# A change to a kernel

A Trainium2 kernel in Tile for eight cores. Each change is traced through the code before it is run; then its result is given, and at the end why.

## The inputs

From the reference program:

~~~python
kernel_name = 'mk_adj_preln_d2_adj_r2_e0e623'
~~~

The reference program's inputs, by name, type and shape, before any split over the cores:

~~~text
x: bfloat16 [3327, 256]
adj: bfloat16 [3327, 3327]
L0_gnn_W_sa: bfloat16 [256, 256]
L0_gnn_a_sa: bfloat16 [1, 512]
L0_gnn_W_gcnb: bfloat16 [256, 256]
L0_gnn_b_gcnb: bfloat16 [256]
L0_gnn_Wa: bfloat16 [1, 512]
L0_gnn_ba: bfloat16 [1]
L0_gnn_Wb: bfloat16 [1, 512]
L0_gnn_bb: bfloat16 [1]
L1_gnn_weight: bfloat16 [256, 256]
L1_gnn_bias: bfloat16 [256]
L1_gnn_node_w: bfloat16 [256, 1]
L1_gnn_edge_w: bfloat16 [256, 256]
~~~

## The kernel

This version passes the check below.

~~~python
import concourse.bass as bass
from concourse import mybir
from concourse.masks import make_identity
BF = mybir.dt.bfloat16
F32 = mybir.dt.float32
ACT = mybir.ActivationFunctionType
ALU = mybir.AluOpType
AX = mybir.AxisListType
N = 3327
RL = 416
SL = 3328
BIG = 9.0e15
EPS = 1e-5
NR = [128, 128, 128, 32]
OFF = [0, 128, 256, 384]
def input_shard_spec():
    return {}
def kernel(tc, ins, outs):
    nc = tc.nc
    x, adj, out = ins["x"], ins["adj"], outs[0]
    W_sa, a_sa = ins["L0_gnn_W_sa"], ins["L0_gnn_a_sa"]
    W_g, b_g = ins["L0_gnn_W_gcnb"], ins["L0_gnn_b_gcnb"]
    Wa, ba, Wb, bb = ins["L0_gnn_Wa"], ins["L0_gnn_ba"], ins["L0_gnn_Wb"], ins["L0_gnn_bb"]
    W1, b1 = ins["L1_gnn_weight"], ins["L1_gnn_bias"]
    nw, Ew = ins["L1_gnn_node_w"], ins["L1_gnn_edge_w"]
    G = [list(range(8))]
    MM = nc.tensor.matmul
    V, A, P = nc.vector, nc.scalar, nc.gpsimd
    pid = nc.partition_id()
    base = nc.snap(pid * RL)
    with (
        tc.sbuf_pool(name="cst", bufs=1) as cst,
        tc.sbuf_pool(name="wk", bufs=2) as wk,
        tc.psum_pool(name="pb", bufs=2) as pb,
        tc.psum_pool(name="psm", bufs=4) as psm,
    ):
        def big():
            return pb.tile([128, 2, 512], F32, name="big", tag="big")
        def small(shape, dt):
            return psm.tile(shape, dt, name="small", tag="small")
        def sb(shape, dt, name, tag=None):
            return cst.tile(shape, dt, name=name, tag=tag or name)
        ms_scope = tc.manual_schedule(engines={mybir.EngineType.PE, mybir.EngineType.DVE, mybir.EngineType.Activation,
                                               mybir.EngineType.Pool, mybir.EngineType.SP})
        ms_scope.__enter__()
        xl = sb([128, 4, 256], BF, "xl")
        nc.sync.dma_start(out=xl[:, 0:3, :], in_=x[bass.ds(base, 384), :].rearrange("(b q) d -> q b d", b=3))
        qbase = nc.snap(pid * 415 + (pid * 6 + 6) // 7 + 384)
        nc.sync.dma_start(out=xl[0:32, 3, :], in_=x[bass.ds(qbase, 32), :])
        adjb = sb([128, 3, SL], BF, "adjb")
        adjq = sb([128, 832], BF, "adjq")
        def load_adj(b):
            nc.sync.dma_start(out=adjb[:, b, 0:N], in_=adj[bass.ds(base + 128 * b, 128), :])
        def load_adjq():
            for g in range(4):
                n = 832 if g < 3 else 831
                nc.sync.dma_start(out=adjq[32 * g:32 * g + 32, 0:n], in_=adj[bass.ds(qbase, 32), 832 * g:832 * g + n])
        wsx = sb([128, 2, 262], BF, "wsx")
        A.dma_start(out=wsx[:, :, 0:256], in_=W_sa[:, :].rearrange("(a p) k -> p a k", a=2))
        vrow = sb([12, 128], BF, "vrow")
        A.dma_start(out=vrow[8:12, :], in_=a_sa[0, :].rearrange("(r k) -> r k", k=128))
        A.dma_start(out=vrow[0:4, :], in_=Wa[0, :].rearrange("(r k) -> r k", k=128))
        A.dma_start(out=vrow[4:8, :], in_=Wb[0, :].rearrange("(r k) -> r k", k=128))
        wgx = sb([128, 2, 258], BF, "wgx")
        nc.sync.dma_start(out=wgx[:, :, 0:256], in_=W_g[:, :].rearrange("(a p) k -> p a k", a=2))
        load_adj(0)
        load_adj(1)
        bgr = sb([1, 258], BF, "bgr")
        ew = sb([128, 2, 256], BF, "ew")
        w1x = sb([128, 2, 258], BF, "w1x")
        b1b = sb([128, 256], BF, "b1b")
        def late_loads(src):
            V.tensor_copy(adjb[0:1, 2, 0:1], src)
            load_adj(2)
            load_adjq()
            nc.sync.dma_start(out=ew[:], in_=Ew[:, :].rearrange("(a p) k -> p a k", a=2))
            nc.sync.dma_start(out=w1x[:, :, 0:256], in_=W1[:, :].rearrange("(a p) k -> p a k", a=2))
            nc.sync.dma_start(out=w1x[:, :, 256:257], in_=nw[:, :].rearrange("(a p) o -> p a o", a=2))
            nc.sync.dma_start(out=b1b[:], in_=b1[:].unsqueeze(0).to_broadcast([128, 256]))
        sra = sb([128, 26], F32, "sra")
        ga = sb([128, 26, 258], BF, "ga")
        hda = sb([128, 26, 258], BF, "hda")
        h1Ta = sb([128, 24, 2, 128], BF, "h1Ta")
        h1Tq = sb([128, 8, 2, 32], BF, "h1Tq")
        supa = sb([128, 26, 258], BF, "supa")
        lga = sb([128, 26], F32, "lga")
        fin = sb([128, 24, 256], BF, "fin")
        finq = sb([32, 8, 256], BF, "finq")
        cc_scope = tc.collective(replica_groups=G, sems=24, shared_outs=[
            sra[:], ga[:], hda[:], h1Ta[:], h1Tq[:], supa[:, :, 0:256], lga[:], fin[:], finq[:]])
        cc = cc_scope.__enter__()
        free_sems = list(cc.sems)
        nhalf = sb([128, 4], F32, "nhalf")
        V.memset(nhalf[:], -0.5)
        scr = sb([128, 1], F32, "scr")
        A.activation(scr[:], nhalf[:, 0:1], ACT.Exp)
        ident = sb([128, 128], BF, "ident")
        make_identity(nc, ident[:])
        ones = sb([128, 512], BF, "ones")
        V.memset(ones[:], 1.0)
        V.memset(supa[:, :, 256:258], 1.0)
        onesf = sb([128, 128], F32, "onesf")
        V.memset(onesf[:], 1.0)
        identf = sb([128, 128], F32, "identf")
        V.tensor_copy(identf[:], ident[:])
        sel4 = sb([128, 32], F32, "sel4")
        V.tensor_reduce(sel4[:], ident[:].rearrange("p (g i) -> p i g", g=4), axis=AX.X, op=ALU.add)
        dupm = sb([128, 1], F32, "dupm")
        V.tensor_scalar(dupm[:], identf[:, 112:113], -1.0e30, None, op0=ALU.mult)
        pr = sb([128, 4, 6], F32, "pr")
        V.memset(pr[:], 0.0)
        lgl = sb([128, 4], F32, "lgl")
        V.memset(lgl[:], 0.0)
        P.dma_start(out=bgr[:, 0:256], in_=b_g[:].unsqueeze(0))
        P.dma_start(out=bgr[:, 256:257], in_=ba[:].unsqueeze(0))
        P.dma_start(out=bgr[:, 257:258], in_=bb[:].unsqueeze(0))
        def warm(n):
            jk = small([128, 512], F32)
            for i in range(n):
                MM(jk[:], lhsT=ones[:, 0:128], rhs=ones[:], start=True, stop=True)
        def send(pairs):
            s = free_sems.pop(0)
            inc = 0
            for dst, src, pat, sizes in pairs:
                inc += cc.remote_dma_broadcast_einops(dst, src, remote_sem=s, repeat=pat, **({"sizes": sizes} if sizes else {}))
            cc.wait_inc(s, inc, acquire=[d for d, _, _, _ in pairs])
        def send_rows(dst, src, b, w):
            if b < 3:
                send([(dst[:, 8 * b:8 * b + 8, 0:w], src[:, b, 0:w], "R q d -> S q R d", None)])
            else:
                send([(dst[:, 24:26, 0:w], src[0:32, 3, 0:w], "R (h p) d -> S (R p) h d", {"h": 2})])
        def send_cols(dst, src):
            send([(dst[:, 0:24].rearrange("q (b R) -> q b R", b=3), src[:, 0:3], "R q b -> S q b R", None),
                  (dst[:, 24:26], src[0:32, 3:4], "R (h p) o -> S (R p) (h o)", {"h": 2})])
        def norm_act(src, dst, b, nr, mv, rs):
            V.scalar_tensor_tensor(rs[:nr, 1:2], mv[:nr, 0:1], -1.0, rs[:nr, 0:1], op0=ALU.mult, op1=ALU.mult)
            A.activation(dst[:nr, b, :], src[:nr, b, :], ACT.Relu, bias=rs[:nr, 1:2], scale=rs[:nr, 0:1])
        def norm_dve(src, dst, b, nr, mv, rs):
            y = wk.tile([128, 256], BF, name="y", tag="y", bufs=2)
            V.tensor_scalar(y[:nr], src[:nr, b, :], mv[:nr, 0:1], rs[:nr, 0:1], op0=ALU.subtract, op1=ALU.mult)
            V.tensor_scalar(dst[:nr, b, :], y[:nr], 0.0, None, op0=ALU.max)
        h0l = sb([128, 4, 256], BF, "h0l")
        h0T = sb([128, 2, RL], BF, "h0T")
        ss = sb([128, 4, 2], F32, "ss")
        nsr = sb([128, 4], F32, "nsr")
        DC = sb([128, 4, 2], F32, "DC")
        gl = sb([128, 4, 258], BF, "gl")
        hdl = sb([128, 4, 258], BF, "hdl")
        vcol = sb([128, 12], BF, "vcol")
        wsT = sb([128, 2, 256], BF, "wsT")
        urep = sb([128, 2, 2, 128], BF, "urep")
        warm(4)
        tw = small([128, 2, 2, 128], BF)
        for kc in range(2):
            for a in range(2):
                nc.tensor.transpose(tw[:, kc, a, :], wsx[:, a, 128 * kc:128 * kc + 128], ident[:])
        A.copy(wsT[:], tw[:].rearrange("p k a d -> p k (a d)"))
        warm(2)
        vt = small([128, 12], BF)
        nc.tensor.transpose(vt[:], vrow[:], ident[0:12, 0:12])
        warm(2)
        mv0 = sb([128, 4, 2], F32, "mv0")
        rs0 = sb([128, 4, 2], F32, "rs0")
        s0 = sb([128, 4, 6], F32, "s0")
        def bn(b):
            V.bn_stats(s0[:NR[b], b, :], xl[:NR[b], b, :])
        def ag(b):
            V.bn_aggr(mv0[:NR[b], b, :], s0[:NR[b], b, :])
        def ep(b):
            V.tensor_scalar(rs0[:NR[b], b, 1:2], mv0[:NR[b], b, 1:2], EPS, None, op0=ALU.add)
            P.tensor_tensor(rs0[:NR[b], b, 0:1], rs0[:NR[b], b, 1:2], nhalf[:NR[b], 0:1], op=ALU.pow)
        bn(0)
        bn(1)
        ag(0)
        bn(2)
        ep(0)
        ag(1)
        bn(3)
        ep(1)
        ag(2)
        V.tensor_copy(vcol[:], vt[:])
        ep(2)
        ag(3)
        norm_act(xl, h0l, 0, 128, mv0[:, 0, :], rs0[:, 0, :])
        ep(3)
        up = small([128, 2, 2], F32)
        for a in range(2):
            for kc in range(2):
                MM(up[:, a, :], lhsT=wsT[:, kc, 128 * a:128 * a + 128],
                   rhs=vcol[:, 8:12].rearrange("p (s k) -> p k s", k=2)[:, kc, :], start=(kc == 0), stop=(kc == 1))
        warm(4)
        norm_dve(xl, h0l, 1, 128, mv0[:, 1, :], rs0[:, 1, :])
        def turn_h0(b, eng):
            o, nr = OFF[b], NR[b]
            tp = small([128, 2, 128], BF)
            for a in range(2):
                nc.tensor.transpose(tp[:, a, :nr], h0l[:nr, b, 128 * a:128 * a + 128], ident[:nr, :nr])
            (V.tensor_copy if eng is V else A.copy)(h0T[:, :, o:o + nr], tp[:, :, :nr])
        turn_h0(0, A)
        uv = wsx[:, :, 256:260].rearrange("p a (s t) -> p a s t", t=2)
        V.tensor_copy(uv[:, :, :, 0], up[:])
        vv = vcol[:, 0:8].rearrange("p (w i a) -> p a i w", w=2, i=2)
        norm_act(xl, h0l, 2, 128, mv0[:, 2, :], rs0[:, 2, :])
        V.tensor_tensor(uv[:, :, :, 1], up[:], uv[:, :, :, 0], op=ALU.subtract)
        V.tensor_copy(wsx[:, :, 260:262], vv[:, :, 1, :])
        V.tensor_copy(wgx[:, :, 256:258], vv[:, :, 0, :])
        turn_h0(1, V)
        norm_dve(xl, h0l, 3, 32, mv0[:, 3, :], rs0[:, 3, :])
        P.tensor_copy(urep[:], wsx[:, :, 256:258].unsqueeze(3).to_broadcast([128, 2, 2, 128]))
        p1, p2 = {}, {}
        def project(b, w):
            o, nr = OFF[b], NR[b]
            t, n, p = ((wsx, 262, p1), (wgx, 258, p2))[w]
            for a in range(2):
                MM(p[b][:nr, 0:n], lhsT=h0T[:, a, o:o + nr], rhs=t[:, a, :], start=(a == 0), stop=(a == 1))
        for b in range(2):
            pp = big()
            p1[b], p2[b] = pp[:, 0, :], pp[:, 1, :]
        project(0, 0)
        project(1, 0)
        turn_h0(2, A)
        turn_h0(3, V)
        p1[2] = small([128, 512], F32)
        p1[3] = small([128, 512], F32)
        project(2, 0)
        project(3, 0)
        project(0, 1)
        project(1, 1)
        for b in range(4):
            V.tensor_copy(pr[:NR[b], b, :], p1[b][:NR[b], 256:262])
        prv = pr[:, :, 0:4].rearrange("p b (s t) -> p b s t", t=2)
        V.tensor_tensor(ss[:], prv[:, :, :, 0], prv[:, :, :, 1], op=ALU.add)
        V.tensor_scalar(nsr[:], ss[:, :, 1], -0.99, None, op0=ALU.mult)
        send_cols(sra, nsr)
        A.activation(DC[:], ss[:], ACT.Exp, scale=-0.01)
        def hd(b, eng):
            nr = NR[b]
            if eng is V:
                V.tensor_scalar(hdl[:nr, b, 0:256], p1[b][:nr, 0:256], DC[:nr, b, 1:2], None, op0=ALU.mult)
            else:
                A.activation(hdl[:nr, b, 0:256], p1[b][:nr, 0:256], ACT.Copy, scale=DC[:nr, b, 1:2])
        def g_out(b, eng):
            (V.tensor_copy if eng is V else A.copy)(gl[:NR[b], b, :], p2[b][:NR[b], 0:258])
            send_rows(ga, gl, b, 258)
        g_out(0, V)
        hd(0, A)
        g_out(1, A)
        slp = small([128, RL], F32)
        for k in range(4):
            MM(slp[:], lhsT=urep[:, k % 2, k // 2, :], rhs=h0T[:, k % 2, :], start=(k == 0), stop=(k == 3))
        slb = sb([128, RL], F32, "slb")
        A.copy(slb[:], slp[:])
        adjT = sb([128, 26, RL], BF, "adjT")
        qc = sb([128, 3, 256], BF, "qc")
        def evac(eng, dst, src):
            (V.tensor_copy if eng is V else A.copy)(dst, src)
        def chunk_group(dst, pick, o, n, eng):
            c0 = 8 * n
            w = min(8, 26 - c0)
            tp = small([128, 8, 128], BF)
            for c in range(c0, c0 + w):
                nc.tensor.transpose(tp[:, c - c0, :], pick(c), ident[:])
            evac(eng, dst[:, c0:c0 + w, o:o + 128], tp[:, :w, :])
        def quad_repeat(src, E_):
            qx = wk.tile([128, 2, 4, 32], BF, name="qx", tag="qx")
            E_.tensor_copy(qx[:], src[:, 384:448].rearrange("p (h k) -> p h k", h=2).unsqueeze(2).to_broadcast([128, 2, 4, 32]))
            return qx
        def quad_transposes(dst, src, qx, eng):
            tp = small([128, 8, 128], BF)
            for e in range(2):
                for b in range(3):
                    nc.tensor.transpose(tp[:, 3 * e + b, :], src[:, 448 * e + 128 * b:448 * e + 128 * b + 128], ident[:])
            for h in range(2):
                nc.tensor.transpose(tp[:, 6 + h, :], qx[:, h].rearrange("p g k -> p (g k)"), ident[:])
            for e in range(2):
                evac(eng, dst[:, 0:24, 384:416].rearrange("p (b g e) i -> p e b g i", b=3, e=2)[:, e],
                              tp[:, 3 * e:3 * e + 3, :].rearrange("p b (g i) -> p b g i", g=4))
            for g in range(4):
                V.tensor_copy(dst[32 * g:32 * g + 32, 24:26, 384:416], tp[32 * g:32 * g + 32, 6:8, 32 * g:32 * g + 32])
        def gather_quads(b, E_):
            av = adjb[:, b, 0:2912].rearrange("p (R i) -> p R i", R=7)
            qv = qc[:, b, :].rearrange("p (h R k) -> p h R k", h=2, R=8)
            E_.tensor_copy(qv[:, :, 0:7, :], av[:, :, 384:416].rearrange("p R (h k) -> p h R k", h=2))
            E_.tensor_copy(qv[:, :, 7, :], adjb[:, b, 3295:3327].rearrange("p (h k) -> p h k", h=2))
            E_.memset(qc[:, b, 112:113], 0.0)
        def adj_group(b, n, eng):
            def pick(c):
                if c < 24:
                    o = (c % 8) * RL + 128 * (c // 8)
                    return adjb[:, b, o:o + 128]
                return qc[:, b, 128 * (c - 24):128 * (c - 24) + 128]
            chunk_group(adjT, pick, OFF[b], n, eng)
        def mask_in_place(ap):
            P.tensor_scalar(ap, ap, BIG, -BIG, op0=ALU.mult, op1=ALU.add)
        adjr = sb([128, 832], BF, "adjr")
        def gather_adjq(E_):
            for e in range(2):
                E_.tensor_copy(adjr[:, 448 * e:448 * e + 384], adjq[:, RL * e:RL * e + 384])
            rv = adjr[:, 384:448].rearrange("p (h e k) -> p h e k", h=2, e=2)
            for e in range(2):
                n = 128 if e == 0 else 96
                E_.tensor_copy(rv[:n, :, e, :], adjq[:n, RL * e + 384:RL * e + 416].rearrange("p (h k) -> p h k", h=2))
            E_.tensor_copy(rv[96:128, :, 1, :], adjq[96:128, 799:831].rearrange("p (h k) -> p h k", h=2))
            E_.memset(adjr[96:128, 400:401], 0.0)
        E = sb([128, 26, RL], BF, "E", tag="E")
        def exps(c0, c1):
            for c in range(c0, c1):
                A.activation(E[:, c, :], slb[:], ACT.Exp, bias=sra[:, c:c + 1], scale=-0.99)
        def mins(lo, hi, cs):
            for c0 in cs:
                c1 = min(26, c0 + 4)
                V.tensor_tensor(E[:, c0:c1, lo:hi], E[:, c0:c1, lo:hi], adjT[:, c0:c1, lo:hi], op=ALU.min)
        def rows_agg(acc, lhs, rhs, bs, w, c0=0, c1=26):
            for c in range(c0, c1):
                for n, b in enumerate(bs):
                    MM(acc[n][:, 0:w], lhsT=lhs[:, c, OFF[b]:OFF[b] + 128], rhs=rhs[:, c, 0:w], start=(c == 0), stop=False if w == 258 else (c == 25))
        def quad_agg(lhs, rhs, w):
            qp = small([128, 258], F32)
            for c in range(26):
                g = c % 4
                MM(qp[32 * g:32 * g + 32, 0:w], lhsT=lhs[:, c, 384:416], rhs=rhs[:, c, 0:w], start=(c < 4), stop=(c >= 22),
                   tile_position=(0, 32 * g), skip_group_check=True)
            qs = wk.tile([128, 258], F32, name="qs", tag="qs")
            A.copy(qs[:, 0:w], qp[:, 0:w])
            return qs
        xh = sb([128, 4, 256], F32, "xh")
        t1 = sb([128, 4, 256], F32, "t1")
        cga = sb([128, 4], F32, "cga")
        def gates(b, pt):
            nr = NR[b]
            gt = wk.tile([128, 2], F32, name="gt", tag="gt", bufs=4)
            V.tensor_tensor(gt[:nr], pt[:nr, 256:258], pr[:nr, b, 4:6], op=ALU.add)
            A.activation(gt[:nr], gt[:nr], ACT.Tanh, scale=0.5)
            yield
            V.tensor_scalar(gt[:nr], gt[:nr], 0.5, 0.5, op0=ALU.mult, op1=ALU.add)
            yield
            V.tensor_tensor(cga[:nr, b:b + 1], gt[:nr, 0:1], DC[:nr, b, 0:1], op=ALU.mult)
            if b < 2:
                V.tensor_scalar(t1[:nr, b, :], pt[:nr, 0:256], gt[:nr, 1:2], None, op0=ALU.mult)
            else:
                A.activation(t1[:nr, b, :], pt[:nr, 0:256], ACT.Copy, scale=gt[:nr, 1:2])
            yield
        x1 = sb([128, 4, 256], F32, "x1")
        xb = xh
        h1l = sb([128, 4, 256], BF, "h1l")
        h1T = sb([128, 4, 2, 128], BF, "h1T")
        supl = sb([128, 4, 256], BF, "supl")
        qT = sb([128, 2, RL], BF, "qT")
        Mhl = sb([128, 2, 2, 256], BF, "Mhl")
        def tail(b, px):
            nr = NR[b]
            cs = wk.tile([128, 2], F32, name="cs", tag="cs", bufs=4)
            V.tensor_scalar(cs[:nr, 0:1], px[:nr, 256:257], DC[:nr, b, 0:1], 1e-5, op0=ALU.mult, op1=ALU.add)
            yield
            V.reciprocal(cs[:nr, 0:1], cs[:nr, 0:1])
            yield
            V.tensor_tensor(cs[:nr, 1:2], cs[:nr, 0:1], cga[:nr, b:b + 1], op=ALU.mult)
            yield
            z = t1[:, b, :]
            V.scalar_tensor_tensor(z[:nr], px[:nr, 0:256], cs[:nr, 1:2], t1[:nr, b, :], op0=ALU.mult, op1=ALU.add)
            A.activation(z[:nr], z[:nr], ACT.Tanh, scale=0.5)
            yield
            V.scalar_tensor_tensor(x1[:nr, b, :], z[:nr], 0.5, xh[:nr, b, :], op0=ALU.mult, op1=ALU.add)
            yield
            st = wk.tile([128, 6], F32, name="st", tag="st", bufs=4)
            V.bn_stats(st[:nr], x1[:nr, b, :])
            yield
            mv = wk.tile([128, 2], F32, name="mv", tag="mv", bufs=4)
            V.bn_aggr(mv[:nr], st[:nr])
            yield
            rs = wk.tile([128, 2], F32, name="rs", tag="rs", bufs=4)
            V.tensor_scalar(rs[:nr, 1:2], mv[:nr, 1:2], EPS, None, op0=ALU.add)
            P.tensor_tensor(rs[:nr, 0:1], rs[:nr, 1:2], nhalf[:nr, 0:1], op=ALU.pow)
            yield
            norm_act(x1, h1l, b, nr, mv, rs)
            yield
            tp = small([128, 2, 128], BF)
            for a in range(2):
                nc.tensor.transpose(tp[:, a, :nr], h1l[:nr, b, 128 * a:128 * a + 128], ident[:nr, :nr])
            V.tensor_copy(h1T[:, b, :, :nr], tp[:, :, :nr])
            if b < 3:
                send([(h1Ta[:, 8 * b:8 * b + 8, :, :], h1T[:, b, :, :], "R p a f -> S p R a f", None)])
            else:
                send([(h1Tq[:], h1T[:, 3, :, 0:32], "R p a f -> S p R a f", None)])
            P.tensor_tensor(xb[:nr, b, :], x1[:nr, b, :], b1b[:nr], op=ALU.add)
            yield
        def step(n, *gens):
            for _ in range(n):
                for g in gens:
                    next(g)
        def sup_of(b):
            nr = NR[b]
            sp = small([128, 257], F32)
            for a in range(2):
                MM(sp[:nr, :], lhsT=h1T[:, b, a, :nr], rhs=w1x[:, a, 0:257], start=(a == 0), stop=(a == 1))
            A.copy(supl[:nr, b, :], sp[:nr, 0:256])
            A.copy(lgl[:nr, b:b + 1], sp[:nr, 256:257])
        def sup_send(b):
            send_rows(supa, supl, b, 256)
        def q_of(b, eng):
            nr, o = NR[b], OFF[b]
            qp = small([128, 2, 128], F32)
            for a1 in range(2):
                for k in range(4):
                    MM(qp[:, a1, :nr], lhsT=Mhl[:, k // 2, k % 2, 128 * a1:128 * a1 + 128], rhs=h1T[:, b, k % 2, :nr], start=(k == 0), stop=(k == 3))
            evac(eng, qT[:, :, o:o + nr], qp[:, :, :nr])
        ems = {}
        mxs = {}
        TAG = {0: "ga", 1: "hda", 2: "adjT"}
        def em_of(b):
            if b not in ems:
                full = {0: [128, 26, 129], 1: [128, 26, 129], 2: [128, 26, 208]}[b]
                t = sb(full, F32, "em%d" % b, tag=TAG[b])
                ems[b] = t[:].rearrange("p c k -> p (c k)")
                mxs[b] = wk.tile([128, 7], F32, name="mx", tag="mx", bufs=3)
                V.memset(mxs[b][:], -3.0e38)
            return ems[b]
        def scores_gen(b, kb, halves=True):
            em, mx = em_of(b), mxs[b]
            o = OFF[b]
            ep = big()
            if kb < 3:
                for h in range(2):
                    for a in range(2):
                        MM(ep[:, h, :].rearrange("p (R q) -> p R q", R=4), lhsT=qT[:, a, o:o + 128],
                           rhs=h1Ta[:, 8 * kb + 4 * h:8 * kb + 4 * h + 4, a, :], start=(a == 0), stop=(a == 1))
                yield
                av = adjb[:, b, :].rearrange("p (R i) -> p R i", R=8)[:, :, 128 * kb:128 * kb + 128]
                for h0, h1 in (((0, 1), (1, 2)) if halves else ((0, 2),)):
                    V.tensor_tensor_reduce(
                        em[:, 1024 * kb + 512 * h0:1024 * kb + 512 * h1].rearrange("p (R q) -> p R q", q=128),
                        ep[:, h0:h1, :].rearrange("p h (R q) -> p (h R) q", R=4), av[:, 4 * h0:4 * h1],
                        scale=1.0, scalar=-3.0e38, op0=ALU.add, op1=ALU.max, accum_out=mx[:, 2 * kb + h0:2 * kb + h0 + 1])
                    yield
            else:
                for h in range(2):
                    for a in range(2):
                        MM(ep[:, 0, 128 * h:128 * h + 128].rearrange("p (R k) -> p R k", R=8), lhsT=qT[:, a, o:o + 128],
                           rhs=h1Tq[:, :, a, 16 * h:16 * h + 16], start=(a == 0), stop=(a == 1))
                V.tensor_tensor_reduce(em[:, 3072:3328], ep[:, 0, 0:256], qc[:, b, :],
                                       scale=1.0, scalar=-3.0e38, op0=ALU.add, op1=ALU.max, accum_out=mx[:, 6:7])
        def scores(b, kb):
            for _ in scores_gen(b, kb, False):
                pass
        def neg_max(src, nr):
            nm = wk.tile([128, 1], F32, name="nm", tag="nm", bufs=4)
            V.tensor_scalar(nm[:nr], src, -1.0, 0.5 * BIG, op0=ALU.mult, op1=ALU.min)
            return nm
        pT = None
        ps = {}
        def probs(b):
            m = wk.tile([128, 1], F32, name="m", tag="m", bufs=4)
            V.tensor_reduce(m[:], mxs[b][:], axis=AX.X, op=ALU.max)
            nm = neg_max(m[:], 128)
            p = wk.tile([128, SL], BF, name="p", tag="p")
            for lo, hi in ((0, 1024), (1024, 2048), (2048, 3328)):
                A.activation(p[:, lo:hi], ems[b][:, lo:hi], ACT.Exp, bias=nm[:])
            ps[b] = p
        def turn(b, n, eng):
            chunk_group(pT, lambda c: ps[b][:, 128 * c:128 * c + 128], OFF[b], n, eng)
        emq = sb([128, 832], F32, "emq")
        mxq = sb([128, 2], F32, "mxq")
        pq = sb([128, 832], BF, "pq")
        def quad_scores():
            ep = big()
            for g in range(4):
                r = slice(32 * g, 32 * g + 32)
                kw = dict(tile_position=(0, 32 * g), skip_group_check=True)
                for e in range(2):
                    for a in range(2):
                        MM(ep[r, e, 0:384].rearrange("p (b q) -> p b q", b=3), lhsT=qT[:, a, 384:416],
                           rhs=h1Ta[:, :, a, :].rearrange("p (b R) q -> p b R q", b=3)[:, :, 2 * g + e, :], start=(a == 0), stop=(a == 1), **kw)
                for h in range(2):
                    for a in range(2):
                        MM(ep[r, 0, 384 + 32 * h:416 + 32 * h].rearrange("p (e k) -> p e k", e=2), lhsT=qT[:, a, 384:416],
                           rhs=h1Tq[:, 2 * g:2 * g + 2, a, 16 * h:16 * h + 16], start=(a == 0), stop=(a == 1), **kw)
            for n, (lo, hi) in enumerate(((0, 448), (448, 832))):
                V.tensor_tensor_reduce(emq[:, lo:hi], ep[:, n, 0:hi - lo], adjr[:, lo:hi], scale=1.0, scalar=-3.0e38,
                                       op0=ALU.add, op1=ALU.max, accum_out=mxq[:, n:n + 1])
            m = wk.tile([128, 1], F32, name="m", tag="m", bufs=4)
            V.tensor_reduce(m[:], mxq[:], axis=AX.X, op=ALU.max)
            yield
            mt = small([1, 128], F32)
            nc.tensor.transpose(mt[:], m[:], identf[:])
            mg = wk.tile([1, 32], F32, name="mg", tag="mg")
            V.tensor_reduce(mg[:], mt[:].rearrange("o (g i) -> o i g", g=4), axis=AX.X, op=ALU.max)
            mr = wk.tile([1, 4, 32], F32, name="mr", tag="mr")
            V.tensor_copy(mr[:], mg[:].unsqueeze(1).to_broadcast([1, 4, 32]))
            yield
            mb = small([128, 1], F32)
            MM(mb[:], lhsT=mr[:].rearrange("o g i -> o (g i)"), rhs=onesf[0:1, 0:1], start=True, stop=True)
            nm = neg_max(mb[:], 128)
            yield
            A.activation(pq[:], emq[:], ACT.Exp, bias=nm[:])
            yield
        natz = sb([128, 4], F32, "natz")
        def node_softmax():
            V.tensor_tensor(lga[:, 24:25], lga[:, 24:25], dupm[:], op=ALU.add)
            m = wk.tile([128, 1], F32, name="m", tag="m", bufs=4)
            V.tensor_reduce(m[:], lga[:], axis=AX.X, op=ALU.max)
            yield
            mt = small([1, 128], F32)
            nc.tensor.transpose(mt[:], m[:], identf[:])
            m1 = wk.tile([1, 1], F32, name="m1", tag="m1")
            V.tensor_reduce(m1[:], mt[:], axis=AX.X, op=ALU.max)
            yield
            mb = small([128, 1], F32)
            MM(mb[:], lhsT=onesf[0:1, :], rhs=m1[:], start=True, stop=True)
            nm = wk.tile([128, 1], F32, name="nm", tag="nm", bufs=4)
            V.tensor_scalar(nm[:], mb[:], -1.0, None, op0=ALU.mult)
            yield
            ex = wk.tile([128, 26], F32, name="ex", tag="ex")
            zs = wk.tile([128, 1], F32, name="zs", tag="zs")
            A.activation(ex[:], lga[:], ACT.Exp, bias=nm[:], accum_out=zs[:])
            A.activation(natz[:], lgl[:], ACT.Exp, bias=nm[:])
            yield
            zp = small([128, 1], F32)
            MM(zp[:], lhsT=onesf[:], rhs=zs[:], start=True, stop=True)
            rz = wk.tile([128, 1], F32, name="rz", tag="rz")
            V.reciprocal(rz[:], zp[:])
            V.tensor_scalar(natz[:], natz[:], rz[:], None, op0=ALU.mult)
            yield
        of = sb([128, 4, 256], BF, "of")
        def finish(b, po):
            nr = NR[b]
            f = wk.tile([128, 2], F32, name="f", tag="f", bufs=4)
            V.tensor_scalar(f[:nr, 0:1], po[:nr, 256:257], 1e-30, None, op0=ALU.max)
            V.reciprocal(f[:nr, 0:1], f[:nr, 0:1])
            V.tensor_tensor(f[:nr, 1:2], f[:nr, 0:1], natz[:nr, b:b + 1], op=ALU.mult)
            V.scalar_tensor_tensor(of[:nr, b, :], po[:nr, 0:256], f[:nr, 1:2], xb[:nr, b, :], op0=ALU.mult, op1=ALU.add)
            if b < 3:
                send([(fin[:, 8 * b:8 * b + 8, :], of[:, b, :], "R q d -> S q R d", None)])
                nc.sync.dma_start(out=out[0:2912, :].rearrange("(R i) d -> i R d", R=7)[128 * b:128 * b + 128], in_=fin[:, 8 * b:8 * b + 7, :])
                nc.sync.dma_start(out=out[2912 + 128 * b:2912 + 128 * b + 128, :], in_=fin[:, 8 * b + 7, :])
            else:
                send([(finq[:], of[0:32, 3, :], "R q d -> S q R d", None)])
                nc.sync.dma_start(out=out[0:2912, :].rearrange("(R i) d -> i R d", R=7)[384:416], in_=finq[:, 0:7, :])
                nc.sync.dma_start(out=out[3296:3327, :], in_=finq[1:32, 7, :])
        pos = {}
        def out_agg(b, c0=0, c1=26):
            if b not in pos:
                pos[b] = small([128, 258], F32)
            for c in range(c0, c1):
                MM(pos[b][:, 0:257], lhsT=pT[:, c, OFF[b]:OFF[b] + 128], rhs=supa[:, c, 0:257], start=(c == 0), stop=(c == 25))
        def combine(qs, w):
            cp = small([128, 258], F32)
            MM(cp[0:32, 0:w], lhsT=sel4[:], rhs=qs[:, 0:w], start=True, stop=(w == 257))
            return cp
        def load_m():
            tp = small([128, 2, 2, 128], BF)
            for kc in range(2):
                for a in range(2):
                    nc.tensor.transpose(tp[:, kc, a, :], ew[:, a, 128 * kc:128 * kc + 128], ident[:])
            A.copy(ewT[:], tp[:].rearrange("p k a d -> p k (a d)"))
            yield
            for a in range(2):
                mp = small([128, 256], F32)
                for kc in range(2):
                    MM(mp[:], lhsT=ewT[:, kc, 128 * a:128 * a + 128], rhs=ewT[:, kc, :], start=(kc == 0), stop=(kc == 1))
                A.copy(Mhl[:, 0, a, :], mp[:])
                V.tensor_tensor(Mhl[:, 1, a, :], mp[:], Mhl[:, 0, a, :], op=ALU.subtract)
            yield
        ewT = sb([128, 2, 256], BF, "ewT")
        def masks(b):
            mask_in_place(adjb[:, b, 0:4 * RL])
            mask_in_place(adjb[:, b, 4 * RL:N])
            mask_in_place(qc[:, b, :])
        adj_group(0, 0, V)
        pp = big()
        p2[2], p2[3] = pp[:, 0, :], pp[:, 1, :]
        project(2, 1)
        project(3, 1)
        hd(1, A)
        hd(2, A)
        hd(3, A)
        g_out(2, V)
        g_out(3, A)
        V.tensor_copy(hdl[:, :, 256:258], DC[:, :, 1:2].to_broadcast([128, 4, 2]))
        for b in range(4):
            send_rows(hda, hdl, b, 258)
        adj_group(1, 0, V)
        adj_group(0, 1, V)
        adj_group(1, 1, V)
        exps(0, 16)
        tacc = big()
        tac = [tacc[:, 0, :], tacc[:, 1, :]]
        rows_agg(tac, adjT, ga, (0, 1), 258, 0, 8)
        adj_group(0, 2, V)
        adj_group(1, 2, V)
        gather_quads(0, V)
        gather_quads(1, V)
        rows_agg(tac, adjT, ga, (0, 1), 258, 8, 16)
        adj_group(0, 3, V)
        adj_group(1, 3, V)
        late_loads(E[0:1, 6, 0:1])
        exps(16, 26)
        rows_agg(tac, adjT, ga, (0, 1), 258, 16, 26)
        for n in range(2):
            MM(tacc[:, n, 0:258], lhsT=ones[0:1, 0:128], rhs=bgr[:], start=False, stop=True)
        for b in range(4):
            P.tensor_scalar(xh[:NR[b], b, :], xl[:NR[b], b, :], 1.0, 0.5, op0=ALU.mult, op1=ALU.add)
        masks(0)
        masks(1)
        gather_quads(2, P)
        gather_adjq(P)
        qx = quad_repeat(adjr, P)
        mins(0, 256, range(0, 26, 4))
        xacc = big()
        xac = [xacc[:, 0, :], xacc[:, 1, :]]
        rows_agg(xac, E, hda, (0, 1), 257, 0, 16)
        adj_group(2, 0, V)
        adj_group(2, 1, V)
        rows_agg(xac, E, hda, (0, 1), 257, 16, 18)
        g0, g1 = gates(0, tac[0]), gates(1, tac[1])
        step(1, g0, g1)
        quad_transposes(adjT, adjr, qx, V)
        adj_group(2, 3, V)
        step(2, g0, g1)
        rows_agg(xac, E, hda, (0, 1), 257, 18, 22)
        adj_group(2, 2, A)
        lm = load_m()
        next(lm)
        rows_agg(xac, E, hda, (0, 1), 257, 22, 26)
        mq = iter(range(0, 26, 4))
        def more_mins(n):
            mins(256, 416, [c for _, c in zip(range(n), mq)])
        more_mins(3)
        masks(2)
        mask_in_place(adjr[:])
        t0, t1_ = tail(0, xac[0]), tail(1, xac[1])
        step(4, t0, t1_)
        more_mins(1)
        ta2 = small([128, 258], F32)
        rows_agg([ta2], adjT, ga, (2,), 258)
        MM(ta2[:, 0:258], lhsT=ones[0:1, 0:128], rhs=bgr[:], start=False, stop=True)
        step(4, t0, t1_)
        tq = quad_agg(adjT, ga, 258)
        more_mins(2)
        step(1, t0, t1_)
        more_mins(1)
        next(lm)
        xa2 = small([128, 258], F32)
        rows_agg([xa2], E, hda, (2,), 257, 0, 4)
        step(1, t0, t1_)
        g2 = gates(2, ta2)
        step(1, g2)
        rows_agg([xa2], E, hda, (2,), 257, 4, 10)
        tq = combine(tq, 258)
        MM(tq[0:32, 0:258], lhsT=ones[0:1, 0:32], rhs=bgr[:], start=False, stop=True)
        g3 = gates(3, tq)
        step(1, g3)
        step(2, g2, g3)
        rows_agg([xa2], E, hda, (2,), 257, 10, 26)
        t2 = tail(2, xa2)
        xq = quad_agg(E, hda, 257)
        step(4, t2)
        q_of(0, A)
        xq = combine(xq, 257)
        q_of(1, A)
        tl = tail(3, xq)
        step(1, tl)
        step(1, t2)
        step(1, tl)
        step(1, t2)
        step(1, tl)
        step(2, t2)
        step(1, tl)
        step(1, t2)
        step(2, tl)
        pT = sb([128, 26, RL], BF, "pT", tag="E")
        sup_of(0)
        sup_of(1)
        sg = scores_gen(0, 0)
        step(1, sg)
        step(1, t2)
        step(2, tl)
        sup_send(0)
        step(1, sg)
        step(1, tl)
        step(1, sg)
        step(1, tl)
        sup_send(1)
        scores(0, 1)
        q_of(2, A)
        scores(1, 0)
        q_of(3, A)
        sup_of(2)
        sup_of(3)
        sup_send(2)
        sup_send(3)
        send_cols(lga, lgl)
        scores(0, 3)
        scores(0, 2)
        probs(0)
        scores(1, 1)
        scores(1, 3)
        scores(1, 2)
        probs(1)
        turn(0, 0, V)
        scores(2, 0)
        turn(0, 1, V)
        scores(2, 1)
        turn(0, 2, V)
        turn(0, 3, V)
        scores(2, 3)
        out_agg(0, 0, 8)
        scores(2, 2)
        probs(2)
        nsm = node_softmax()
        next(nsm)
        qg = quad_scores()
        next(qg)
        out_agg(0, 8, 16)
        next(nsm)
        next(qg)
        turn(1, 0, V)
        next(nsm)
        next(nsm)
        out_agg(0, 16, 26)
        next(qg)
        next(nsm)
        next(qg)
        turn(1, 1, V)
        finish(0, pos[0])
        turn(1, 2, V)
        turn(1, 3, V)
        out_agg(1, 0, 13)
        turn(2, 0, V)
        turn(2, 1, V)
        out_agg(1, 13, 26)
        turn(2, 2, V)
        turn(2, 3, V)
        finish(1, pos[1])
        qx = quad_repeat(pq, V)
        out_agg(2, 0, 13)
        quad_transposes(pT, pq, qx, A)
        out_agg(2, 13, 26)
        finish(2, pos[2])
        finish(3, combine(quad_agg(pT, supa, 257), 257))
        cc_scope.__exit__(None, None, None)
        ms_scope.__exit__(None, None, None)
~~~

## The check

Each version is built for the chip and then run in the instruction-level simulator with its race detector on. The run must end, and the outputs must be finite and agree with the reference within bounds. A version can fail by a data race, a semaphore race, a deadlock, NaN or inf, wrong values, a read of memory that it has not written, or a refusal by the build. The simulator fills memory that was never written with NaN and refuses most reads of bytes that still belong to an earlier tile. Tile gives a tile its slot at its first write; tiles of one tag take their slots in the order in which the code first writes them, while other ready work may be reordered; a deadlock over slots is found when the kernel is built.

## Change 1, to the kernel above

~~~diff
--- before.py
+++ after.py
@@ -61,19 +61,19 @@
         A.dma_start(out=vrow[8:12, :], in_=a_sa[0, :].rearrange("(r k) -> r k", k=128))
         A.dma_start(out=vrow[0:4, :], in_=Wa[0, :].rearrange("(r k) -> r k", k=128))
         A.dma_start(out=vrow[4:8, :], in_=Wb[0, :].rearrange("(r k) -> r k", k=128))
+        ew = sb([128, 2, 256], BF, "ew")
+        A.dma_start(out=ew[:], in_=Ew[:, :].rearrange("(a p) k -> p a k", a=2))
         wgx = sb([128, 2, 258], BF, "wgx")
         nc.sync.dma_start(out=wgx[:, :, 0:256], in_=W_g[:, :].rearrange("(a p) k -> p a k", a=2))
         load_adj(0)
         load_adj(1)
         bgr = sb([1, 258], BF, "bgr")
-        ew = sb([128, 2, 256], BF, "ew")
         w1x = sb([128, 2, 258], BF, "w1x")
         b1b = sb([128, 256], BF, "b1b")
         def late_loads(src):
             V.tensor_copy(adjb[0:1, 2, 0:1], src)
             load_adj(2)
             load_adjq()
-            nc.sync.dma_start(out=ew[:], in_=Ew[:, :].rearrange("(a p) k -> p a k", a=2))
             nc.sync.dma_start(out=w1x[:, :, 0:256], in_=W1[:, :].rearrange("(a p) k -> p a k", a=2))
             nc.sync.dma_start(out=w1x[:, :, 256:257], in_=nw[:, :].rearrange("(a p) o -> p a o", a=2))
             nc.sync.dma_start(out=b1b[:], in_=b1[:].unsqueeze(0).to_broadcast([128, 256]))
@@ -149,6 +149,24 @@
         vcol = sb([128, 12], BF, "vcol")
         wsT = sb([128, 2, 256], BF, "wsT")
         urep = sb([128, 2, 2, 128], BF, "urep")
+        ewT = sb([128, 2, 256], BF, "ewT")
+        Mhl = sb([128, 2, 2, 256], BF, "Mhl")
+        def load_m():
+            tp = small([128, 2, 2, 128], BF)
+            for kc in range(2):
+                for a in range(2):
+                    nc.tensor.transpose(tp[:, kc, a, :], ew[:, a, 128 * kc:128 * kc + 128], ident[:])
+            A.copy(ewT[:], tp[:].rearrange("p k a d -> p k (a d)"))
+            yield
+            mp = small([128, 2, 256], F32)
+            for a in range(2):
+                for kc in range(2):
+                    MM(mp[:, a, :], lhsT=ewT[:, kc, 128 * a:128 * a + 128], rhs=ewT[:, kc, :], start=(kc == 0), stop=(kc == 1))
+            yield
+            A.copy(Mhl[:, 0], mp[:])
+            yield
+            V.tensor_tensor(Mhl[:, 1], mp[:], Mhl[:, 0], op=ALU.subtract)
+            yield
         warm(4)
         tw = small([128, 2, 2, 128], BF)
         for kc in range(2):
@@ -158,7 +176,9 @@
         warm(2)
         vt = small([128, 12], BF)
         nc.tensor.transpose(vt[:], vrow[:], ident[0:12, 0:12])
-        warm(2)
+        lm = load_m()
+        next(lm)
+        warm(1)
         mv0 = sb([128, 4, 2], F32, "mv0")
         rs0 = sb([128, 4, 2], F32, "rs0")
         s0 = sb([128, 4, 6], F32, "s0")
@@ -188,7 +208,8 @@
             for kc in range(2):
                 MM(up[:, a, :], lhsT=wsT[:, kc, 128 * a:128 * a + 128],
                    rhs=vcol[:, 8:12].rearrange("p (s k) -> p k s", k=2)[:, kc, :], start=(kc == 0), stop=(kc == 1))
-        warm(4)
+        next(lm)
+        warm(2)
         norm_dve(xl, h0l, 1, 128, mv0[:, 1, :], rs0[:, 1, :])
         def turn_h0(b, eng):
             o, nr = OFF[b], NR[b]
@@ -216,23 +237,29 @@
         for b in range(2):
             pp = big()
             p1[b], p2[b] = pp[:, 0, :], pp[:, 1, :]
+        def keep(b):
+            V.tensor_copy(pr[:NR[b], b, :], p1[b][:NR[b], 256:262])
         project(0, 0)
         project(1, 0)
         turn_h0(2, A)
         turn_h0(3, V)
+        keep(0)
+        keep(1)
+        next(lm)
         p1[2] = small([128, 512], F32)
         p1[3] = small([128, 512], F32)
         project(2, 0)
         project(3, 0)
+        keep(2)
+        keep(3)
         project(0, 1)
         project(1, 1)
-        for b in range(4):
-            V.tensor_copy(pr[:NR[b], b, :], p1[b][:NR[b], 256:262])
         prv = pr[:, :, 0:4].rearrange("p b (s t) -> p b s t", t=2)
         V.tensor_tensor(ss[:], prv[:, :, :, 0], prv[:, :, :, 1], op=ALU.add)
         V.tensor_scalar(nsr[:], ss[:, :, 1], -0.99, None, op0=ALU.mult)
         send_cols(sra, nsr)
         A.activation(DC[:], ss[:], ACT.Exp, scale=-0.01)
+        next(lm)
         def hd(b, eng):
             nr = NR[b]
             if eng is V:
@@ -346,7 +373,6 @@
         h1T = sb([128, 4, 2, 128], BF, "h1T")
         supl = sb([128, 4, 256], BF, "supl")
         qT = sb([128, 2, RL], BF, "qT")
-        Mhl = sb([128, 2, 2, 256], BF, "Mhl")
         def tail(b, px):
             nr = NR[b]
             cs = wk.tile([128, 2], F32, name="cs", tag="cs", bufs=4)
@@ -546,21 +572,6 @@
             cp = small([128, 258], F32)
             MM(cp[0:32, 0:w], lhsT=sel4[:], rhs=qs[:, 0:w], start=True, stop=(w == 257))
             return cp
-        def load_m():
-            tp = small([128, 2, 2, 128], BF)
-            for kc in range(2):
-                for a in range(2):
-                    nc.tensor.transpose(tp[:, kc, a, :], ew[:, a, 128 * kc:128 * kc + 128], ident[:])
-            A.copy(ewT[:], tp[:].rearrange("p k a d -> p k (a d)"))
-            yield
-            for a in range(2):
-                mp = small([128, 256], F32)
-                for kc in range(2):
-                    MM(mp[:], lhsT=ewT[:, kc, 128 * a:128 * a + 128], rhs=ewT[:, kc, :], start=(kc == 0), stop=(kc == 1))
-                A.copy(Mhl[:, 0, a, :], mp[:])
-                V.tensor_tensor(Mhl[:, 1, a, :], mp[:], Mhl[:, 0, a, :], op=ALU.subtract)
-            yield
-        ewT = sb([128, 2, 256], BF, "ewT")
         def masks(b):
             mask_in_place(adjb[:, b, 0:4 * RL])
             mask_in_place(adjb[:, b, 4 * RL:N])
@@ -618,8 +629,6 @@
         step(2, g0, g1)
         rows_agg(xac, E, hda, (0, 1), 257, 18, 22)
         adj_group(2, 2, A)
-        lm = load_m()
-        next(lm)
         rows_agg(xac, E, hda, (0, 1), 257, 22, 26)
         mq = iter(range(0, 26, 4))
         def more_mins(n):
@@ -638,7 +647,6 @@
         more_mins(2)
         step(1, t0, t1_)
         more_mins(1)
-        next(lm)
         xa2 = small([128, 258], F32)
         rows_agg([xa2], E, hda, (2,), 257, 0, 4)
         step(1, t0, t1_)
@@ -658,69 +666,73 @@
         xq = combine(xq, 257)
         q_of(1, A)
         tl = tail(3, xq)
+        step(1, t2)
         step(1, tl)
         step(1, t2)
         step(1, tl)
         step(1, t2)
         step(1, tl)
-        step(2, t2)
+        step(1, t2)
+        step(1, tl)
+        pT = sb([128, 26, RL], BF, "pT", tag="E")
+        step(1, t2)
+        step(1, tl)
+        sup_of(0)
+        sg = scores_gen(0, 0)
+        step(1, sg)
         step(1, tl)
         step(1, t2)
         step(2, tl)
-        pT = sb([128, 26, RL], BF, "pT", tag="E")
-        sup_of(0)
         sup_of(1)
-        sg = scores_gen(0, 0)
-        step(1, sg)
-        step(1, t2)
-        step(2, tl)
         sup_send(0)
+        sg2 = scores_gen(0, 1)
+        step(1, sg2)
         step(1, sg)
         step(1, tl)
         step(1, sg)
+        q_of(2, A)
         step(1, tl)
         sup_send(1)
-        scores(0, 1)
-        q_of(2, A)
+        step(2, sg2)
         scores(1, 0)
         q_of(3, A)
+        scores(0, 2)
+        scores(0, 3)
+        probs(0)
+        scores(1, 1)
         sup_of(2)
         sup_of(3)
+        send_cols(lga, lgl)
         sup_send(2)
         sup_send(3)
-        send_cols(lga, lgl)
-        scores(0, 3)
-        scores(0, 2)
-        probs(0)
-        scores(1, 1)
         scores(1, 3)
         scores(1, 2)
         probs(1)
+        nsm = node_softmax()
+        next(nsm)
         turn(0, 0, V)
         scores(2, 0)
+        next(nsm)
         turn(0, 1, V)
         scores(2, 1)
+        next(nsm)
         turn(0, 2, V)
         turn(0, 3, V)
+        next(nsm)
+        out_agg(0, 0, 8)
         scores(2, 3)
-        out_agg(0, 0, 8)
+        next(nsm)
         scores(2, 2)
         probs(2)
-        nsm = node_softmax()
-        next(nsm)
+        out_agg(0, 8, 20)
         qg = quad_scores()
         next(qg)
-        out_agg(0, 8, 16)
-        next(nsm)
-        next(qg)
         turn(1, 0, V)
-        next(nsm)
-        next(nsm)
-        out_agg(0, 16, 26)
-        next(qg)
-        next(nsm)
         next(qg)
         turn(1, 1, V)
+        out_agg(0, 20, 26)
+        next(qg)
+        next(qg)
         finish(0, pos[0])
         turn(1, 2, V)
         turn(1, 3, V)
~~~

### Trace

1. The diff, in order.
 - `ew` is loaded by `A.dma_start` at the start instead of by SP inside `late_loads`.
 - `ewT`, `Mhl` and `load_m` move up. `mp` becomes one small tile `[128, 2, 256]` F32, and the generator now has four yields.
 - Two `next(lm)` calls go in early, and two warm counts shrink.
 - `keep(b)` splits the four `pr` copies; a third and a fourth `next(lm)` follow.
 - The later `Mhl`, `load_m`, `ewT` and `next(lm)` lines go.
 - The closing schedule is reordered: `t2`/`tl` steps, `sg2`, `q_of(2)`, `scores(0, 2)`, `send_cols(lga, lgl)`, `nsm`, `qg` and the `out_agg` splits.

2. Names and first reads. `ew` is written by its DMA on the ACT queue before `nc.tensor.transpose(tp[:, kc, a, :], ew[...], ident[:])`. Tile generates the completion wait, and `ident` comes from `make_identity` before that. `ewT` is written by `A.copy` in the first `next(lm)` and read by the matmuls in the second. `Mhl[:, 0]` is written in the third, `Mhl[:, 1]` in the fourth, and the first reader is `q_of(0, A)` much later. The same tiles exist in the `cst` pool with the same shapes, so SBUF does not grow.

3. Is `mp` legal? 2 × 256 × 4 = 2048 bytes, exactly one bank. The group a=0 closes before a=1 starts. The Trainium skill's PSUM page states that `first_mm` clears bits over the bank and leaves the data, so the finished a=0 half survives a=1's start. `V.tensor_tensor(Mhl[:, 1], mp[:], Mhl[:, 0], ...)` has one PSUM input and one SBUF input, within that page's limit of one PSUM tensor. ACT reads `mp` first, and the VectorE read depends on ACT's result, so the two do not meet in the bank.

4. Could the longer life of `mp` lock the small tag (4 slots)? Small tiles in order: jk, tw, jk, vt, lm tp, jk, up, mp, jk, turn0, turn1, turn2, turn3, p1[2], p1[3], slp, adj tiles. With strict rotation, turn2 would need `mp`'s slot. Its release would come from a VectorE subtract that stands after `keep(2)`, and `keep(2)` needs PE work after turn2, which would be a cycle.

5. Strict rotation does not fit the printed kernel, though. There `pos[0]` is open while nsm's mt, qg's mt, turn(1, 0) and nsm's mb follow, and mb is the fourth tile after it. `out_agg(0, 16, 26)` comes on PE after mb, so rotation would already have locked that passing version. Slots are therefore taken from the free ones, and the count of live tiles decides.

6. Live count near the front. After the second `next(lm)`: up, mp, then warm's jk, then turn0's tp make four; vt was released by `V.tensor_copy(vcol[:], vt[:])`, tw and lm's tp by ACT copies. up ends at the `uv[:, :, :, 1]` subtract, before turn1. turn1, turn2 and turn3 then live beside mp only. Next come mp, p1[2], p1[3] (three) and slp (four). The first adj tile needs either mp, freed by the fourth `next(lm)`, or slp, freed by `A.copy(slb[:], slp[:])`. Neither waits on that adj tile. Four slots suffice.

7. Does `keep` collide with PE? `keep(0)` reads bank `pp[:, 0, :]`, while `project(0, 1)` writes `pp[:, 1, :]`, another bank. p1[2] and p1[3] are separate small banks. `pr` is zeroed beforehand, and `keep(3)` writes 32 rows as the loop did. All four copies precede `ss`.

8. Do the generators run the right number of times? `tail` yields ten times. t2: 4, then 5, 6, 7, 8, 9, 10. tl: 1, 2, 3, 4, 5, 6, then 7 and 8, then 9, 10. Neither is advanced an eleventh time. `sg` gets three steps and `sg2` gets 1 + 2, matching the three yields with `halves=True`; both halves run before `probs(0)`. `nsm` gets five for five yields, and `qg` four for four. `lm` gets four for four.

9. Big slots (two). `sg` holds one and `sg2` the other. `sg`'s two reductions precede `step(2, sg2)`, and only then does `scores(1, 0)` ask for a slot. Its wait is on VectorE work printed earlier. Before them, xacc's last readers are step 4 of t0 and t1.

10. Moved reads. `sg` reads `h1Ta[:, 0:8]`, sent at t0's tenth step; `sg2` reads 8:16 from t1's. `scores(0, 2)` reads 16:24, after t2's tenth step. `scores(0, 3)` reads `h1Tq`, after tl's tenth. `q_of(2, A)` follows t2's tenth step and `q_of(3, A)` follows tl's. `probs(0)` comes after kb 0, 1, 2 and 3, so all 3328 columns of `em` are written; the unused maximum column keeps its -3.0e38.

11. `send_cols(lga, lgl)` stands after `sup_of(2)` and `sup_of(3)`, so all four `lgl` columns are filled, and `cc.wait_inc` comes before `node_softmax`. Sends stay at 1 + 4 + 4 + 4 + 4 + 1 + 4 = 22 of 24 semaphores, each popped once. Every core runs the same order, so the exchange of pop positions agrees across cores. The body of `wait_inc` is not printed.

12. Tail of the kernel. `pT` is first written by `turn(0, 0, V)`, after the last `E` reader `quad_agg(E, hda, 257)`. `out_agg` for row 0 covers 0–8, 8–20, 20–26, starting at c=0 and stopping at 25, with no chunk repeated. Beside `pos[0]` the small tiles are short lived: zp, turn tiles, qg's mt and mb. `probs(2)` needs a `p` slot, and ps[0] is finished at `turn(0, 3, V)`. nsm's `m` and `nm` fit four buffers. `natz` is finished by nsm's fifth step, before `finish(0, pos[0])`; `pq` is complete at qg's fourth step, before `quad_repeat(pq, V)`.

13. Weighing. No read precedes its write, and every generator count fits. The riskiest new access is `mp`, held from the second to the fourth `next(lm)`. It is closed by its early release at `V.tensor_tensor(Mhl[:, 1], mp[:], ...)` and by the live count of at most four. The forecast is that the version passes, with the remaining doubt in the unprinted collective helper.

Verdict before the run: it passes the check (chance of passing: 88 in 100).

### Result

The version passed the check.

## Why change 1 passed

A near version read memory that it had not written, or went out of bounds:

~~~text
concourse.bass_interp.WorkerFailure: Worker process crashed during simulation: 1 (exit code 1), 3 (exit code 1), 7 (exit code 1), 8 (exit code 1)
Worker 1 raised RuntimeError: Attempt to read data for sbuf tensor h1T_407 (id: 62) accessed memory that's uninitialized
(The other workers' errors are in this exception's `raised`, and on stderr.)
~~~

From that version to this one:

~~~diff
--- before.py
+++ after.py
@@ -676,7 +676,10 @@
         step(1, tl)
         pT = sb([128, 26, RL], BF, "pT", tag="E")
+        step(1, t2)
+        step(1, tl)
         sup_of(0)
         sg = scores_gen(0, 0)
         step(1, sg)
+        step(1, tl)
         step(1, t2)
         step(2, tl)
~~~

The reordered steps of `t2` and `tl` are where this could most easily break. `tail` writes `h1T[:, b]` only in its tenth segment (`V.tensor_copy(h1T[:, b, :, :nr], tp[:, :, :nr])`), and nothing but the `step` lines advances it.

Here `t2` has 4 steps already and takes six more: five before `sup_of(0)`, and a sixth just before `step(2, tl)`. `tl` takes five before `sup_of(0)`, then 1, 2, 1 and 1, which is ten. So `h1T[:, 2]` is written before `q_of(2, A)`, and `h1T[:, 3]` before `q_of(3, A)`.

The near version lacks one `step(1, t2)` and two `step(1, tl)`. `t2` ends at 9 and `tl` at 8, so blocks 2 and 3 of `h1T` are never written, nor sent into `h1Ta` and `h1Tq`. Its message names `h1T`. The reader is likely `q_of(2, A)`, the first to use block 2 in code order; the message does not name the instruction.

The rule comes from the code (ten yields in `tail`) and the message (never-written SBUF is refused). A generator left short raises no error in Python.

On a chip. No chip run of this version is shown, and a pass in the simulator leaves that open.

The trace in hindsight. The forecast was right. Step 8 decided it: its counts, recounted, are ten yields of `tail` and ten steps each for `t2` and `tl`, and step 10 tied them to `q_of(2, A)` and `q_of(3, A)`. One clause of step 2 is false: the first reader of `Mhl[:, 0]` is the subtract in the fourth `next(lm)`, not `q_of(0, A)`; that read too follows its write, so the verdict stands. Step 13 calls `mp` the riskiest access, but the near version broke at the step counts instead, which step 8 had closed. Step 5 rests on an inference about slots, drawn from the passing kernel's `pos[0]`; the build's success settles that `mp` causes no slot deadlock. Step 11 leaves `wait_inc` unseen; it only declares a count, which holds later accesses of the acquired buffers.

To carry over, when a change redistributes hand-advanced generator steps, count the steps each generator has received before every reader of what its last segment writes; one step short can leave part of that buffer unwritten, as with blocks of `h1T` here, without any build error.
